# A change to a kernel

A Trainium2 kernel in raw Bass. Each change is traced through the code before it is run; then its result is given, and at the end why.

## The inputs

From the reference program:

~~~python
kernel_name = 'mk_conv_preact_d4_conv_nhwc32_r2_df3bb2'
~~~

The reference program's inputs, by name, type and shape:

~~~text
x: float32 [32, 32, 32, 32]
L0_conv_weight: float32 [1, 32, 32, 32, 32, 9]
L0_conv_bias_p: float32 [1, 32, 32, 32]
L0_conv_gamma: float32 [32]
L0_conv_beta: float32 [32]
L1_conv_weights: float32 [32, 32, 32, 32, 3, 3]
L2_conv_weight: float32 [1, 32, 32, 32, 32, 9]
L2_conv_bias_p: float32 [1, 32, 32, 32]
L2_conv_gamma: float32 [32]
L2_conv_beta: float32 [32]
L3_conv_weight: float32 [32, 32, 560, 32]
L3_conv_idx_a: int32 [496]
L3_conv_idx_b: int32 [496]
~~~

## The kernel

This version passes the check below. Parts that the changes do not touch are left out, as marked.

~~~python
from contextlib import ExitStack
import concourse.bass as bass
from concourse import mybir
F32 = mybir.dt.float32
F16 = mybir.dt.float16
BF16 = mybir.dt.bfloat16
I32 = mybir.dt.int32
ALU = mybir.AluOpType
ACT = mybir.ActivationFunctionType
X = mybir.AxisListType.X
P = 128
B = C = H = W = 32
G = 4
V = 32 // G
U = 32
ROW = V * B
STATE = U * ROW
TAPS = 3
# ... lines 19 to 28 stand in the diff
GN_EPS = 1e-5
BN_EPS = 1e-5
HALF_SCALE = 1024.0
PAIRS = W * (W - 1) // 2
FEATS = 2 * W + PAIRS
FT = 5
FP = FEATS // FT
C4 = 4
NK = V * C // C4
POS = G * C4
FCOL = POS * B
W3CHUNK = FT * POS * W
def build(nc, x, w_conv, bias, gamma_beta, w_mix, mats, sel_rows, sel_index, is_linear, out):
    ctx = ExitStack()
    with ctx:
        def sb(name, shape, dt):
            return ctx.enter_context(nc.sbuf_tensor(name, shape, dt))
        def sem(name):
            return ctx.enter_context(nc.semaphore(name))
        def sems(name, n):
            return [sem(f"{name}{i}") for i in range(n)]
        state_a = sb("state_a", [P, STATE], F32)
        state_b = sb("state_b", [P, STATE], F32)
# ... lines 52 to 76 stand in the diff
        linear = sb("linear", [FP, FT], F32)
        parts = work[0:KC, :].bitcast(BF16).rearrange("p (g n) -> p g n", g=G)
        feats = [state_b[0:FP, n * FT * FCOL:(n + 1) * FT * FCOL].rearrange("p (t n) -> p t n", t=FT) for n in range(2)]
        xn = [state_b[:, i * 1024:(i + 1) * 1024] for i in range(V)]
        thirds = signs[:, :, :].bitcast(BF16).rearrange("p s (k n) -> p s k n", k=3)
        left = state_b[0:FP, 7168:7168 + 2 * FCOL].rearrange("p (s n) -> p s n", s=2)
# ... lines 83 to 90 stand in the diff
        w_in = sems("w_in", RING)
        signs_made = sem("signs_made")
        abs_made = sem("abs_made")
        conv_done = sem("conv_done")
        bank_free = sem("bank_free")
        window_in = sems("window_in", 2)
# ... lines 97 to 102 stand in the diff
        norm_made = sems("norm_made", 3)
# ... lines 104 to 113 stand in the diff
        relu_total = sems("relu_total", 2)
        inverse = sem("inverse")
        root = sem("root")
        dve_chain = sem("dve_chain")
        act_chain = sem("act_chain")
        transposed = sem("transposed")
        t_hi = sem("t_hi")
        t_rest = sem("t_rest")
        t_mid = sem("t_mid")
        t_lo = sem("t_lo")
        parts_out = sems("parts_out", 2)
        parts_in = sem("parts_in")
        gathered = sem("gathered")
        left_made = sem("left_made")
        feats_made = sem("feats_made")
        mixed = sem("mixed")
        result_made = sem("result_made")
        out_sem = sem("out_sem")
        block = ctx.enter_context(nc.Block())
        states = [(state_a, state_b), (state_a, state_b), (state_b, state_a)]
        def rows(t, c):
            return t[:, c * CU * ROW:(c + 1) * CU * ROW]
        @block.sync
        def _(sp):
            def load_weights(layer, u, slot):
                if layer < 3:
                    sp.dma_start(wring[0:KC, slot, :], w_conv[layer][u]).then_inc(w_in[slot], 16)
# ... lines 141 to 155 stand in the diff
            zi = zeros.bitcast(I32)
            for edge in (0, PAD - 1):
                sp.dma_start(image[:, edge, :, :].rearrange("c v b -> c (v b)"), zi).then_inc(border_in, 16)
                sp.dma_start(image[:, 1:PAD - 1, edge, :],
                             zi[:, 0:U * B].rearrange("c (u b) -> c u b", u=U)).then_inc(border_in, 16)
            sp.wait_ge(border_in, 64)
            for layer in range(3):
# ... lines 163 to 181 stand in the diff
                    else:
                        sp.wait_ge(signs_made, U * (layer // 2) + u + 1)
                        sp.wait_ge(abs_made, U * (layer // 2) + u + 1)
                with sp.Fori(0, U // RING - 1) as it:
                    for s in range(RING):
                        slot_used(it * RING + s)
                        load_weights(layer, it * RING + s + RING, s)
                        if s % 2:
                            sp.wait_ge(conv_done, it * RING + (U * layer + s + 1))
# ... lines 191 to 194 left out
            def load_mix(k, slot):
                sp.wait_ge(mixed, k + (1 - RING))
                load_weights(3, k, slot)
            for i in range(V):
                n = i % 2
                sp.wait_ge(t_lo, i + 1)
                sp.dma_start(parts_dram[:, :, :, i, :].rearrange("g w k n -> (g w) k n"),
                             thirds[:, n, :, :]).then_inc(parts_out[n], 16)
                sp.wait_ge(parts_out[n], 16 * (i // 2 + 1))
                for k in range(3):
                    sp.dma_start(parts[k * W:(k + 1) * W, :, i * C * B:(i + 1) * C * B],
                                 parts_dram[:, :, k, i, :].rearrange("g w n -> w g n")).then_inc(parts_in, 16)
            with sp.Fori(1, NK // RING) as it:
                for s in range(RING):
                    load_mix(it * RING + s, s)
# ... lines 210 to 216 stand in the diff
                pool.dma_start(dst, src).then_inc(consts_in, 16)
            with pool.Fori(0, NK // 4) as it:
# ... lines 219 to 225 stand in the diff
            def link(ins):
                chain[0] += 1
                ins.then_inc(act_chain, 1)
            def square(layer):
# ... lines 230 to 275 stand in the diff
                act.activation(norm[:, i * 1024:(i + 1) * 1024], state_a[:, i * 1024:(i + 1) * 1024],
                               ACT.Square).then_inc(squares[3], 1)
            take_root(rstd[:, 0:B], tmp_a[:, 0:B], 6)
            for i in range(V):
                n = i % 2
                act.wait_ge(xn_made[3], i + 1)
                if i >= 2:
                    act.wait_ge(parts_out[n], 16 * (i // 2))
                act.activation(thirds[:, n, 0, :], xn[i], ACT.Copy).then_inc(t_hi, 1)
                act.wait_ge(t_rest, i + 1)
                act.activation(thirds[:, n, 1, :], xn[i], ACT.Copy).then_inc(t_mid, 1)
            with act.Fori(0, NK // 2) as it:
                for g in range(2 * FT):
                    act.wait_ge(gathered, it * (2 * FT) + g + 1)
                    act.activation(left[:, g % 2, :], psum[0:FP, 2 + g % 2, :], ACT.Copy).then_inc(left_made, 1)
        @block.vector
        def _(dve):
            chain = [0]
            def link(ins):
                chain[0] += 1
                ins.then_inc(dve_chain, 1)
                dve.wait_ge(dve_chain, chain[0])
            def inverse_root(out, var, tmp, eps, nth):
                link(dve.tensor_scalar(var, var, eps, None, ALU.add))
                dve.reciprocal(tmp, var).then_inc(inverse, 1)
                dve.wait_ge(root, nth)
                link(dve.tensor_tensor(tmp, out, out, ALU.mult))
                link(dve.tensor_tensor(tmp, tmp, var, ALU.mult))
# ... lines 304 to 313 stand in the diff
                return t.rearrange("p (u k b) -> p u b k", u=U // 2, b=B)
            for layer in range(3):
# ... lines 316 to 369 stand in the diff
                        with dve.Fori(0, V // RING) as half:
                            for s in range(RING):
                                dve.wait_ge(conv_done, half * RING + (U * layer + wg * V + s + 1))
                                for g in range(G):
                                    res = scratch[g * C:(g + 1) * C, bass.ds((half * RING + (wg * V + s)) * ROW, ROW)]
# ... lines 375 to 424 stand in the diff
                dve.tensor_reduce(sc[:, 13:14], relu_sums[:, :], X, ALU.add).then_inc(relu_red[m], 1)
                dve.wait_ge(relu_total[m], 1)
                link(dve.tensor_scalar(sc[:, 14:15], psum[:, 4, 24:25], 1.0 / (BN_COUNT * C), None, ALU.mult))
                for c in range(NCHUNK):
                    dve.scalar_tensor_tensor(rows(st, c), rows(scratch, c), sc[:, 14:15], rows(st, c),
                                             ALU.mult, ALU.add).then_inc(state_done[layer], 1)
            dve.wait_ge(state_done[2], NCHUNK)
            old = state_b[:, :].rearrange("p (w i b) -> p i b w", w=W, b=B)
            for i in range(V):
# ... lines 434 to 447 stand in the diff
            m_op, r_op = (t.unsqueeze(1).to_broadcast([P, C, B]) for t in (mn, rs))
            for i in range(V + 2):
                if i < V:
                    t = xn[i].rearrange("p (c b) -> p c b", b=B)
                    link(dve.tensor_tensor(t, state_a[:, i * 1024:(i + 1) * 1024].rearrange("p (c b) -> p c b", b=B),
                                           m_op, ALU.subtract))
                    dve.tensor_tensor(t, t, r_op, ALU.mult).then_inc(xn_made[3], 1)
                if 1 <= i <= V:
                    dve.wait_ge(xn_made[3], i)
                    dve.wait_ge(t_hi, i)
                    dve.tensor_tensor(xn[i - 1], xn[i - 1], thirds[:, (i - 1) % 2, 0, :], ALU.subtract).then_inc(t_rest, 1)
                if i >= 2:
                    dve.wait_ge(t_rest, i - 1)
                    dve.wait_ge(t_mid, i - 1)
                    dve.tensor_tensor(thirds[:, i % 2, 2, :], xn[i - 2], thirds[:, i % 2, 1, :],
                                      ALU.subtract).then_inc(t_lo, 1)
            def products(k, n):
                for t in range(FT):
                    dve.wait_ge(left_made, k * FT + (t + 1))
                    dve.scalar_tensor_tensor(feats[n][:, t, :], psum[0:FP, 4 + (n * FT + t) % 2, :], linear[:, t:t + 1],
                                             left[:, (n * FT + t) % 2, :], ALU.add, ALU.mult).then_inc(feats_made, 1)
# ... lines 469 to 475 stand in the diff
                add_result(it * 2, 0)
                products(it * 2 + 2, 0)
                add_result(it * 2 + 1, 1)
            products(NK - 1, 1)
            add_result(NK - 2, 0)
# ... lines 481 to 523 stand in the diff
                    continue
# ... lines 525 to 540 stand in the diff
                for side in range(2):
                    last = pe.matmul(psum[0:FP, 2 + 2 * side + bank, :], sel[:, side, t * FP:(t + 1) * FP], cols,
                                     start=True, stop=True)
# ... lines 544 to 556 stand in the diff
                n = s % 2
                pe.wait_ge(w_in[s], fill)
                for t in range(FT):
                    if ahead:
                        pe.wait_ge(feats_made, k * FT + (FT + t - 1))
# ... lines 562 to 574 left out
def _rearranged(np, inputs):
    x = inputs["x"]
    xs = x.reshape(B, C, H, G, V).transpose(3, 1, 2, 4, 0).reshape(P, STATE)
# ... lines 578 to 584 stand in the diff
    b2 = inputs["L2_conv_bias_p"].reshape(C, G, V, W).transpose(1, 0, 3, 2).reshape(P, U * V)
    gb = np.stack([np.tile(inputs[n], G) for n in
                   ("L0_conv_gamma", "L0_conv_beta", "L2_conv_gamma", "L2_conv_beta")], axis=1)
    w3 = inputs["L3_conv_weight"].reshape(C // C4, C4, G, V, FT, FP, W)
    w3 = w3.transpose(3, 0, 5, 4, 1, 2, 6).reshape(NK, FP, W3CHUNK)
    p = np.arange(P)
    mats = np.stack([p[:, None] // C == p // C, np.ones((P, P), bool), p[:, None] % C == p % C,
# ... lines 592 to 615 left out
~~~

## The check

Each version is built for the chip and then run in the instruction-level simulator with its race detector on. The run must end, and the outputs must be finite and agree with the reference within bounds. A version can fail by a data race, a semaphore race, a deadlock, NaN or inf, wrong values, a read of memory that it has not written, or a refusal by the build. The simulator fills memory that was never written with NaN and refuses most reads of bytes that still belong to an earlier tile.

## Change 1, to the kernel above

~~~diff
--- before.py
+++ after.py
@@ -19,10 +19,10 @@
 KC = TAPS * C
 CHUNK = V * G * TAPS * C
 PAD = U + 2
-SLOTS = V + 2
 UC = 2
 RING = 4
-NCHUNK = 4
+ACT_ABS = 512
+NCHUNK = 8
 CU = U // NCHUNK
 GN_COUNT = C * H * 2
 BN_COUNT = B * H * W
@@ -52,25 +52,28 @@
         work = sb("work", [P, 2 * STATE], F32)
         norm = work[:, 0:STATE]
         norm16 = norm.bitcast(F16)
-        WIN = G * UC * SLOTS * B
+        WIN = UC * PAD * B
         window = [work[0:KC, STATE + n * WIN:STATE + (n + 1) * WIN] for n in range(2)]
-        zeros = work[0:C, STATE:STATE + PAD * B]
-        sel_i = work[0:KC, 0:2 * FEATS].bitcast(I32).rearrange("p (s n) -> p s n", s=2)
+        SPARE = STATE + 2 * WIN
+        zeros = work[0:C, SPARE:SPARE + PAD * B]
+        sel_i = work[0:KC, SPARE + PAD * B:SPARE + PAD * B + 2 * FEATS].bitcast(I32).rearrange("p (s n) -> p s n", s=2)
         wring = sb("wring", [P, RING, CHUNK], F32)
         signs = sb("signs", [P, 2, CHUNK], F16)
         bias_sb = [sb(f"bias{m}", [P, U * V], F32) for m in range(2)]
         gb_sb = sb("gb_sb", [P, 4], F32)
         mats_sb = sb("mats_sb", [P, 4, P], F32)
         in_quadrant, everywhere, same_channel, same_pair = (mats_sb[:, n, :] for n in range(4))
-        red = sb("red", [P, 2, 512], F32)
-        mean = sb("mean", [P, 512], F32)
-        rstd = sb("rstd", [P, 512], F32)
-        tmp_a = sb("tmp_a", [P, 512], F32)
-        tmp_b = sb("tmp_b", [P, 512], F32)
-        abs_sums = sb("abs_sums", [P, U], F32)
+        stats = sb("stats", [P, 6, 512], F32)
+        red = stats[:, 0:2, :]
+        mean, rstd, tmp_a, tmp_b = (stats[:, n, :] for n in range(2, 6))
+        u_sums = stats[:, 0:2, :].rearrange("p s n -> p (s n)")
+        u_squares = stats[:, 2:4, :].rearrange("p s n -> p (s n)")
+        u_squared = [tmp_a[:, 0:ROW], tmp_b[:, 0:ROW]]
+        abs_sums = sb("abs_sums", [P, 2 * U], F32)
+        row_sums = sb("row_sums", [P, U * V], F32)
+        square_sums = sb("square_sums", [P, U], F32)
         abs_sum = sb("abs_sum", [P, 1], F32)
-        sc = sb("sc", [P, 16], F32)
-        bst = sb("bst", [P, STATE // 512, 6], F32)
+        sc = sb("sc", [P, 32], F32)
         relu_sums = sb("relu_sums", [P, NCHUNK], F32)
         sel = sb("sel", [KC, 2, FEATS], BF16)
         row_id = sb("row_id", [KC, 1], F32)
@@ -83,8 +86,9 @@
         psum = ctx.enter_context(nc.psum_tensor("psum", [P, 8, 512], F32))
         image = nc.dram_tensor("image", (C, PAD, PAD, B), I32, kind="Internal").ap()
         parts_dram = nc.dram_tensor("parts_dram", (G, W, 3, V, C * B), BF16, kind="Internal").ap()
-        x_in = sem("x_in")
+        x_in = sems("x_in", NCHUNK)
         consts_in = sem("consts_in")
+        mats_in = sem("mats_in")
         zeros_set = sem("zeros_set")
         border_in = sem("border_in")
         sel_made = sem("sel_made")
@@ -97,6 +101,7 @@
         image_in = [sems(f"image_in{l}_", NCHUNK) for l in range(3)]
         squares = sems("squares", 4)
         gn_red = sems("gn_red", 4)
+        gn_acc = sems("gn_acc", 4)
         gn_sums = sems("gn_sums", 4)
         xn_made = sems("xn_made", 4)
         hi_made = sems("hi_made", 3)
@@ -104,10 +109,12 @@
         state_done = sems("state_done", 4)
         abs_red = sems("abs_red", 2)
         abs_total = sems("abs_total", 2)
-        bn_mean_in = sems("bn_mean_in", 2)
-        bn_mean = sems("bn_mean", 2)
-        bn_var_in = sems("bn_var_in", 2)
-        bn_var = sems("bn_var", 2)
+        rows_summed = sem("rows_summed")
+        rows_squared = sem("rows_squared")
+        u_row_squared = sem("u_row_squared")
+        u_row_summed = sem("u_row_summed")
+        bn_sums_in = sems("bn_sums_in", 2)
+        bn_sums = sems("bn_sums", 2)
         bn_affine = sems("bn_affine", 2)
         relu_made = sems("relu_made", 2)
         relu_red = sems("relu_red", 2)
@@ -141,15 +148,13 @@
                 else:
                     sp.dma_start(wring[0:FP, slot, 0:W3CHUNK], w_mix[u]).then_inc(w_in[slot], 16)
             def load_window(n, u):
-                dst = window[n].bitcast(I32).rearrange("p (g u n) -> p g u n", g=G, u=UC)
                 for tap in range(TAPS):
-                    src = image[:, bass.ds(u + tap, UC), :, :]
-                    for g in range(G):
-                        sp.dma_start(dst[tap * C:(tap + 1) * C, g, :, :],
-                                     src[:, :, g * V:g * V + SLOTS, :].rearrange("c u s b -> c u (s b)")
-                                     ).then_inc(window_in[n], 16)
+                    sp.dma_start(window[n][tap * C:(tap + 1) * C, :].bitcast(I32),
+                                 image[:, bass.ds(u + tap, UC), :, :].rearrange("c u v b -> c (u v b)")
+                                 ).then_inc(window_in[n], 16)
             for c in range(NCHUNK):
-                sp.dma_start(rows(state_a, c), rows(x, c)).then_inc(x_in, 16)
+                sp.dma_start(rows(state_a, c), rows(x, c)).then_inc(x_in[c], 16)
+            sp.dma_start(mats_sb[:, :, :], mats).then_inc(mats_in, 16)
             for s in range(RING):
                 load_weights(0, s, s)
             sp.wait_ge(zeros_set, 1)
@@ -163,19 +168,21 @@
                 ni = norm.bitcast(I32).rearrange("p (u n) -> p u n", u=U)
                 if layer:
                     for n in range(2):
-                        sp.wait_ge(window_in[n], 16 * TAPS * G * 8 * layer)
+                        sp.wait_ge(window_in[n], 16 * TAPS * 8 * layer)
+                    sp.wait_ge(conv_done, U * layer)
                 for c in range(NCHUNK):
                     sp.wait_ge(norm_made[layer], c + 1)
                     for g in range(G):
                         sp.dma_start(image[:, 1 + c * CU:1 + (c + 1) * CU, 1 + g * V:1 + (g + 1) * V, :]
                                      .rearrange("c u v b -> c u (v b)"),
                                      ni[g * C:(g + 1) * C, c * CU:(c + 1) * CU, :]).then_inc(image_in[layer][c], 16)
-                for c in range(NCHUNK):
+                    if c == 1:
+                        for d in range(2):
+                            sp.wait_ge(image_in[layer][d], 16 * G)
+                        load_window(0, 0)
+                        load_window(1, UC)
+                for c in range(2, NCHUNK):
                     sp.wait_ge(image_in[layer][c], 16 * G)
-                if layer:
-                    sp.wait_ge(conv_done, U * layer)
-                load_window(0, 0)
-                load_window(1, UC)
                 def slot_used(u):
                     if layer == 1:
                         sp.wait_ge(conv_done, U * layer + u + 1)
@@ -210,7 +217,7 @@
         @block.gpsimd
         def _(pool):
             pool.memset(zeros, 0.0).then_inc(zeros_set, 1)
-            for n, (dst, src) in enumerate([(mats_sb[:, :, :], mats), (gb_sb[:, :], gamma_beta),
+            for n, (dst, src) in enumerate([(gb_sb[:, :], gamma_beta),
                                             (bias_sb[0][:, :], bias[0]), (bias_sb[1][:, :], bias[1]),
                                             (sel_i, sel_index), (row_id[:, :], sel_rows),
                                             (linear[:, :], is_linear)]):
@@ -219,7 +226,7 @@
                 pool.wait_ge(result_made, it * 4 + 4)
                 pool.dma_start(out[:, bass.ds(it * 512, 512)], state_a[:, bass.ds(it * 512, 512)]).then_inc(out_sem, 16)
             pool.wait_ge(out_sem, 16 * (NK // 4))
-        CONSTS = 16 * 7
+        CONSTS = 16 * 6
         @block.scalar
         def _(act):
             chain = [0]
@@ -230,46 +237,65 @@
                 st, scratch = states[layer]
                 for c in range(NCHUNK):
                     if layer == 0:
-                        act.wait_ge(x_in, 64)
+                        act.wait_ge(x_in[c], 16)
                     else:
-                        act.wait_ge(*(state_done[0], c + 1) if layer == 1 else (bank_free, RING + 2 * U))
+                        act.wait_ge(state_done[0], c + 1)
                     act.activation(rows(scratch, c), rows(st, c), ACT.Square).then_inc(squares[layer], 1)
             def take_root(out, inv, nth):
                 act.wait_ge(inverse, nth)
                 act.activation(out, inv, ACT.Sqrt).then_inc(root, 1)
             for layer in range(3):
                 st, scratch = states[layer]
-                square(layer)
+                if layer < 2:
+                    square(layer)
                 n_stat = ROW if layer < 2 else 512
                 take_root(rstd[:, 0:n_stat], tmp_a[:, 0:n_stat], 2 * layer + 1 - layer // 2)
                 if layer == 1:
+                    with act.Fori(0, U // 2) as it:
+                        for s in range(2):
+                            act.wait_ge(bank_free, it * 2 + (RING + U * layer + s + 1))
+                            act.wait_ge(u_row_summed, it * 2 + s)
+                            act.activation(u_squared[s], scratch[:, bass.ds((it * 2 + s) * ROW, ROW)],
+                                           ACT.Square).then_inc(u_row_squared, 1)
                     continue
                 m = layer // 2
                 hi = norm16.rearrange("p (u v k b) -> p u v k b", u=U, v=V, k=2)[:, :, :, 0, :]
                 t = scratch[:, :].rearrange("p (u v b) -> p u v b", u=U, v=V)
                 for c in range(NCHUNK):
                     act.wait_ge(xn_made[layer], c + 1)
-                    for h in range(2):
-                        us = slice(c * CU + h * CU // 2, c * CU + (h + 1) * CU // 2)
-                        act.activation(hi[:, us], t[:, us], ACT.Copy).then_inc(hi_made[layer], 1)
-                for u in range(2):
+                    us = slice(c * CU, (c + 1) * CU)
+                    act.activation(hi[:, us], t[:, us], ACT.Copy).then_inc(hi_made[layer], 1)
+                def take_signs(u, col, s):
+                    if m or s or not isinstance(u, int):
+                        act.wait_ge(signs_made, u + U * m)
+                    act.activation(tmp_a[0:KC, 0:ACT_ABS], wring[0:KC, s, CHUNK - ACT_ABS:CHUNK], ACT.Abs,
+                                   accum_out=abs_sums[0:KC, col])
+                    act.activation(signs[0:KC, s % 2, :], wring[0:KC, s, :], ACT.Sign).then_inc(signs_made, 1)
+                def square_row(u, col):
+                    if m or not isinstance(u, int) or u:
+                        act.wait_ge(rows_squared, u + U * m)
+                    act.wait_ge(bank_free, u + (RING + U * layer + 1))
+                    act.activation(tmp_b[:, 0:ROW], scratch[:, bass.ds(u * ROW, ROW)], ACT.Square,
+                                   accum_out=square_sums[:, col]).then_inc(rows_squared, 1)
+                for u in range(RING):
                     act.wait_ge(w_in[u], 16 * (8 * layer + 1))
-                    if m:
-                        act.wait_ge(conv_done, U * layer)
-                    act.activation(signs[0:KC, u, :], wring[0:KC, u, :], ACT.Sign).then_inc(signs_made, 1)
-                for u in range(2, RING):
-                    act.wait_ge(w_in[u], 16 * (8 * layer + 1))
-                    act.wait_ge(conv_done, U * layer + u - 1)
-                    act.activation(signs[0:KC, u % 2, :], wring[0:KC, u, :], ACT.Sign).then_inc(signs_made, 1)
+                    if u >= 2 or m:
+                        act.wait_ge(conv_done, U * layer + max(u - 1, 0))
+                    take_signs(u, slice(U + u, U + u + 1), u)
+                    if u >= 2:
+                        square_row(u - 2, slice(u - 2, u - 1))
                 with act.Fori(1, U // RING) as it:
                     for s in range(RING):
                         act.wait_ge(w_in[s], it * 16 + 16 * (8 * layer + 1))
                         act.wait_ge(conv_done, it * RING + (U * layer + s - 1))
-                        act.activation(signs[0:KC, s % 2, :], wring[0:KC, s, :], ACT.Sign).then_inc(signs_made, 1)
+                        take_signs(it * RING + s, bass.ds(it * RING + (U + s), 1), s)
+                        square_row(it * RING + (s - 2), bass.ds(it * RING + (s - 2), 1))
+                for u in range(U - 2, U):
+                    square_row(u, slice(u, u + 1))
                 take_root(sc[:, 11:12], sc[:, 15:16], 2 + 3 * m)
-                act.wait_ge(bn_affine[m], 2)
                 for c in range(NCHUNK):
-                    act.activation(rows(scratch, c), rows(scratch, c), ACT.Relu, scale=sc[:, 4:5], bias=sc[:, 5:6],
+                    act.wait_ge(bn_affine[m], c + 1)
+                    act.activation(rows(scratch, c), rows(scratch, c), ACT.Relu,
                                    accum_out=relu_sums[:, c:c + 1]).then_inc(relu_made[m], 1)
             for i in range(V):
                 act.wait_ge(transposed, i + 1)
@@ -304,10 +330,6 @@
                 link(dve.tensor_scalar(tmp, tmp, -0.5, 1.5, ALU.mult, ALU.add))
                 link(dve.tensor_tensor(out, out, tmp, ALU.mult))
             dve.memset(sc[:, :], 0.0).then_inc(bank_free, RING)
-            dve.wait_ge(consts_in, CONSTS)
-            for side in range(2):
-                dve.tensor_scalar(sel[:, side, :], sel_i[:, side, :], row_id[:, 0:1], None,
-                                  ALU.is_equal).then_inc(sel_made, 1)
             def pairs_of_v(t):
                 return t.rearrange("p (u r) -> p r u", r=ROW)
             def pairs_of_u(t):
@@ -316,54 +338,48 @@
                 st, scratch = states[layer]
                 by_v = layer < 2
                 n_stat = ROW if by_v else 512
-                def reduce(side, t):
-                    if by_v:
-                        dve.tensor_reduce(red[:, side, 0:ROW], pairs_of_v(t), X, ALU.add).then_inc(gn_red[layer], 1)
-                    else:
-                        dve.tensor_reduce(red[:, side, :].rearrange("p (u b) -> p u b", b=B), pairs_of_u(t), X,
-                                          ALU.add).then_inc(gn_red[layer], 1)
-                if layer == 0:
-                    dve.wait_ge(x_in, 64)
-                elif layer == 1:
-                    dve.wait_ge(state_done[0], NCHUNK)
-                else:
-                    dve.wait_ge(bank_free, RING + 2 * U)
-                reduce(0, st[:, :])
-                dve.wait_ge(squares[layer], NCHUNK)
-                reduce(1, scratch[:, :])
+                mn, rs, ta, tb = (t[:, 0:n_stat] for t in (mean, rstd, tmp_a, tmp_b))
+                if by_v:
+                    dve.wait_ge(squares[layer], NCHUNK)
+                    dve.tensor_reduce(red[:, 1, 0:ROW], pairs_of_v(scratch[:, :]), X, ALU.add).then_inc(gn_red[layer], 1)
+                    dve.wait_ge(gn_acc[layer], 1)
+                    dve.tensor_copy(red[:, 0, 0:ROW], psum[:, 4, 0:ROW]).then_inc(gn_red[layer], 1)
                 dve.wait_ge(gn_sums[layer], 1)
-                sums = psum[:, 4, 0:n_stat]
-                sums2 = psum[:, 5, 0:n_stat]
-                mn, rs, ta, tb = (t[:, 0:n_stat] for t in (mean, rstd, tmp_a, tmp_b))
-                link(dve.tensor_scalar(mn, sums, 1.0 / GN_COUNT, None, ALU.mult))
+                sums = psum[:, 5, 0:n_stat]
+                sums2 = psum[:, 6, 0:n_stat]
+                link(dve.tensor_scalar(mn, sums, 1.0 / GN_COUNT / (C if by_v else 1), None, ALU.mult))
                 link(dve.tensor_tensor(ta, mn, mn, ALU.mult))
                 link(dve.scalar_tensor_tensor(tb, sums2, 1.0 / GN_COUNT, ta, ALU.mult, ALU.subtract))
                 inverse_root(rs, tb, ta, GN_EPS, 2 * layer + 1 - layer // 2)
                 if layer != 1:
                     link(dve.tensor_scalar(rs, rs, HALF_SCALE, None, ALU.mult))
                 dst = norm if layer == 1 else scratch
-                for c in range(NCHUNK):
-                    if by_v:
-                        view = [rows(t, c).rearrange("p (u r) -> p u r", r=ROW) for t in (st, dst)]
-                        m_op, r_op = (t.unsqueeze(1).to_broadcast([P, CU, ROW]) for t in (mn, rs))
-                    else:
-                        view = [rows(t, c).rearrange("p (u k b) -> p u k b", u=CU // 2, b=B) for t in (st, dst)]
-                        m_op, r_op = (t[:, c * CU // 2 * B:(c + 1) * CU // 2 * B].rearrange("p (u b) -> p u b", b=B)
-                                      .unsqueeze(2).to_broadcast([P, CU // 2, 2 * V, B]) for t in (mn, rs))
-                    link(dve.tensor_tensor(view[1], view[0], m_op, ALU.subtract))
-                    dve.tensor_tensor(view[1], view[1], r_op, ALU.mult).then_inc(
-                        norm_made[1] if layer == 1 else xn_made[layer], 1)
-                if layer != 1:
-                    halves = norm16.rearrange("p (u v k b) -> p u v k b", u=U, v=V, k=2)
-                    t = scratch[:, :].rearrange("p (u v b) -> p u v b", u=U, v=V)
-                    for c in range(NCHUNK):
-                        dve.wait_ge(xn_made[layer], c + 1)
-                        dve.wait_ge(hi_made[layer], 2 * (c + 1))
-                        for h in range(2):
-                            us = slice(c * CU + h * CU // 2, c * CU + (h + 1) * CU // 2)
-                            last = dve.tensor_tensor(halves[:, us, :, 1, :], t[:, us], halves[:, us, :, 0, :],
-                                                     ALU.subtract)
-                        last.then_inc(norm_made[layer], 1)
+                halves = norm16.rearrange("p (u v k b) -> p u v k b", u=U, v=V, k=2)
+                t4 = scratch[:, :].rearrange("p (u v b) -> p u v b", u=U, v=V)
+                for c in range(NCHUNK + 1):
+                    if c < NCHUNK:
+                        if by_v:
+                            view = [rows(t, c).rearrange("p (u r) -> p u r", r=ROW) for t in (st, dst)]
+                            m_op, r_op = (t.unsqueeze(1).to_broadcast([P, CU, ROW]) for t in (mn, rs))
+                        else:
+                            view = [rows(t, c).rearrange("p (u k b) -> p u k b", u=CU // 2, b=B) for t in (st, dst)]
+                            m_op, r_op = (t[:, c * CU // 2 * B:(c + 1) * CU // 2 * B]
+                                          .rearrange("p (u b) -> p u b", b=B)
+                                          .unsqueeze(2).to_broadcast([P, CU // 2, 2 * V, B]) for t in (mn, rs))
+                        link(dve.tensor_tensor(view[1], view[0], m_op, ALU.subtract))
+                        dve.tensor_tensor(view[1], view[1], r_op, ALU.mult).then_inc(
+                            norm_made[1] if layer == 1 else xn_made[layer], 1)
+                    if c and layer != 1:
+                        us = slice((c - 1) * CU, c * CU)
+                        dve.wait_ge(xn_made[layer], c)
+                        dve.wait_ge(hi_made[layer], c)
+                        dve.tensor_tensor(halves[:, us, :, 1, :], t4[:, us], halves[:, us, :, 0, :],
+                                          ALU.subtract).then_inc(norm_made[layer], 1)
+                if layer == 0:
+                    dve.wait_ge(consts_in, CONSTS)
+                    for side in range(2):
+                        dve.tensor_scalar(sel[:, side, :], sel_i[:, side, :], row_id[:, 0:1], None,
+                                          ALU.is_equal).then_inc(sel_made, 1)
                 if layer == 1:
                     src = st[:, :].rearrange("p (h v b) -> p h v b", h=H, b=B)
                     for wg in range(G):
@@ -375,50 +391,72 @@
                                     old = src[wg * C:(wg + 1) * C, g * V:(g + 1) * V, bass.ds(half * RING + s, 1), :]
                                     last = dve.tensor_tensor(
                                         res.rearrange("p (v b) -> p v b", b=B),
-                                        psum[g * C:(g + 1) * C, s, 0:ROW].rearrange("p (v b) -> p v b", b=B),
+                                        psum[g * C:(g + 1) * C, s % 2 * 2:s % 2 * 2 + 2, :].rearrange(
+                                            "p k (v g b) -> p (k v) g b", g=G, b=B)[:, :, g, :],
                                         old.rearrange("p v o b -> p v (o b)"), ALU.add)
                                 last.then_inc(bank_free, 1)
+                                u = half * RING + (wg * V + s)
+                                res = scratch[:, bass.ds(u * ROW, ROW)].rearrange("p (v b) -> p b v", b=B)
+                                dve.wait_ge(bank_free, half * RING + (RING + U * layer + wg * V + s + 1))
+                                dve.tensor_reduce(u_sums[:, bass.ds(u * B, B)], res, X, ALU.add)
+                                dve.wait_ge(u_row_squared, half * RING + (wg * V + s + 1))
+                                dve.tensor_reduce(u_squares[:, bass.ds(u * B, B)],
+                                                  u_squared[s % 2].rearrange("p (v b) -> p b v", b=B),
+                                                  X, ALU.add).then_inc(u_row_summed, 1)
                     continue
                 m = layer // 2
+                bias_sq = tmp_b[:, ROW:2 * ROW]
+                dve.wait_ge(consts_in, CONSTS)
+                link(dve.tensor_tensor(bias_sq, bias_sb[m][:, :], bias_sb[m][:, :], ALU.mult))
+                link(dve.tensor_reduce(sc[:, 16:17], bias_sb[m][:, :], X, ALU.add))
+                link(dve.tensor_reduce(sc[:, 17:18], bias_sq, X, ALU.add))
                 with dve.Fori(0, U // RING) as it:
                     for s in range(RING):
+                        u = it * RING + s
                         dve.wait_ge(w_in[s], it * 16 + 16 * (8 * layer + 1))
-                        dve.tensor_reduce(abs_sums[0:KC, bass.ds(it * RING + s, 1)], wring[0:KC, s, :], X, ALU.add,
+                        dve.tensor_reduce(abs_sums[0:KC, bass.ds(u, 1)], wring[0:KC, s, 0:CHUNK - ACT_ABS], X, ALU.add,
                                           apply_absolute_value=True).then_inc(abs_made, 1)
                         dve.wait_ge(conv_done, it * RING + (U * layer + s + 1))
                         dve.tensor_reduce(
-                            scratch[:, bass.ds((it * RING + s) * ROW, ROW)].rearrange("p (v b) -> p v b", b=B),
+                            scratch[:, bass.ds(u * ROW, ROW)].rearrange("p (v b) -> p v b", b=B),
                             psum[:, s, :].rearrange("p (v k b) -> p v b k", k=2, b=B), X, ALU.add
                         ).then_inc(bank_free, 1)
+                        dve.wait_ge(bank_free, it * RING + (RING + U * layer + s + 1))
+                        dve.tensor_reduce(row_sums[:, bass.ds(u * V, V)],
+                                          scratch[:, bass.ds(u * ROW, ROW)].rearrange("p (v b) -> p v b", b=B),
+                                          X, ALU.add).then_inc(rows_summed, 1)
                 dve.wait_ge(abs_made, U * (m + 1))
+                dve.wait_ge(signs_made, U * (m + 1))
                 dve.tensor_reduce(abs_sum[0:KC, :], abs_sums[0:KC, :], X, ALU.add).then_inc(abs_red[m], 1)
+                dve.wait_ge(rows_summed, U * (m + 1))
+                link(dve.tensor_tensor(bias_sq, row_sums[:, :], bias_sb[m][:, :], ALU.mult))
+                link(dve.tensor_reduce(sc[:, 18:19], bias_sq, X, ALU.add))
+                link(dve.tensor_reduce(sc[:, 19:20], row_sums[:, :], X, ALU.add))
+                dve.wait_ge(rows_squared, U * (m + 1))
+                link(dve.tensor_reduce(sc[:, 20:21], square_sums[:, :], X, ALU.add))
+                link(dve.tensor_scalar(sc[:, 21:22], sc[:, 18:19], 2.0, None, ALU.mult))
+                link(dve.tensor_scalar(sc[:, 22:24], sc[:, 16:18], float(B), None, ALU.mult))
                 dve.wait_ge(abs_total[m], 1)
                 link(dve.tensor_scalar(sc[:, 0:1], psum[:, 4, 0:1], 1.0 / (KC * U * CHUNK) / HALF_SCALE, None, ALU.mult))
-                dve.wait_ge(bank_free, RING + U * (layer + 1))
+                link(dve.scalar_tensor_tensor(sc[:, 2:3], sc[:, 19:20], sc[:, 0:1], sc[:, 22:23], ALU.mult, ALU.add))
+                link(dve.scalar_tensor_tensor(sc[:, 24:25], sc[:, 20:21], sc[:, 0:1], sc[:, 21:22], ALU.mult, ALU.add))
+                dve.scalar_tensor_tensor(sc[:, 3:4], sc[:, 24:25], sc[:, 0:1], sc[:, 23:24], ALU.mult,
+                                         ALU.add).then_inc(bn_sums_in[m], 1)
+                dve.wait_ge(bn_sums[m], 1)
+                link(dve.tensor_scalar(sc[:, 6:8], psum[:, 4, 8:10], 1.0 / BN_COUNT, None, ALU.mult))
+                link(dve.tensor_tensor(sc[:, 8:9], sc[:, 6:7], sc[:, 6:7], ALU.mult))
+                link(dve.tensor_tensor(sc[:, 10:11], sc[:, 7:8], sc[:, 8:9], ALU.subtract))
+                inverse_root(sc[:, 11:12], sc[:, 10:11], sc[:, 15:16], BN_EPS, 2 + 3 * m)
+                link(dve.tensor_tensor(sc[:, 4:5], sc[:, 11:12], gb_sb[:, 2 * m:2 * m + 1], ALU.mult))
+                link(dve.tensor_tensor(sc[:, 12:13], sc[:, 4:5], sc[:, 6:7], ALU.mult))
+                link(dve.tensor_tensor(sc[:, 5:6], gb_sb[:, 2 * m + 1:2 * m + 2], sc[:, 12:13], ALU.subtract))
+                link(dve.tensor_tensor(sc[:, 25:26], sc[:, 4:5], sc[:, 0:1], ALU.mult))
+                offset = tmp_b[:, 0:ROW]
+                link(dve.tensor_scalar(offset, bias_sb[m][:, :], sc[:, 4:5], sc[:, 5:6], ALU.mult, ALU.add))
                 for c in range(NCHUNK):
                     y = rows(scratch, c).rearrange("p (r b) -> p r b", b=B)
-                    bs = bias_sb[m][:, c * CU * V:(c + 1) * CU * V].unsqueeze(2).to_broadcast([P, CU * V, B])
-                    link(dve.scalar_tensor_tensor(y, y, sc[:, 0:1], bs, ALU.mult, ALU.add))
-                    n = CU * ROW // 512
-                    for q in range(n):
-                        last = dve.bn_stats(bst[:, c * n + q, :], scratch[:, (c * n + q) * 512:(c * n + q + 1) * 512])
-                        if c == NCHUNK - 1 and q == n - 1:
-                            link(last)
-                dve.bn_aggr(sc[:, 2:4], bst[:, :, :].rearrange("p n s -> p (n s)")).then_inc(bn_mean_in[m], 1)
-                dve.wait_ge(bn_mean_in[m], 1)
-                dve.wait_ge(bn_mean[m], 1)
-                link(dve.tensor_scalar(sc[:, 6:7], psum[:, 4, 8:9], 1.0 / G, None, ALU.mult))
-                link(dve.tensor_tensor(sc[:, 7:8], sc[:, 2:3], sc[:, 6:7], ALU.subtract))
-                link(dve.tensor_tensor(sc[:, 8:9], sc[:, 7:8], sc[:, 7:8], ALU.mult))
-                dve.tensor_tensor(sc[:, 9:10], sc[:, 8:9], sc[:, 3:4], ALU.add).then_inc(bn_var_in[m], 1)
-                dve.wait_ge(bn_var[m], 1)
-                link(dve.tensor_scalar(sc[:, 10:11], psum[:, 4, 16:17], 1.0 / G, None, ALU.mult))
-                inverse_root(sc[:, 11:12], sc[:, 10:11], sc[:, 15:16], BN_EPS, 2 + 3 * m)
-                dve.tensor_tensor(sc[:, 4:5], sc[:, 11:12], gb_sb[:, 2 * m:2 * m + 1], ALU.mult).then_inc(bn_affine[m], 1)
-                dve.wait_ge(bn_affine[m], 1)
-                link(dve.tensor_tensor(sc[:, 12:13], sc[:, 4:5], sc[:, 6:7], ALU.mult))
-                dve.tensor_tensor(sc[:, 5:6], gb_sb[:, 2 * m + 1:2 * m + 2], sc[:, 12:13],
-                                  ALU.subtract).then_inc(bn_affine[m], 1)
+                    off = offset[:, c * CU * V:(c + 1) * CU * V].unsqueeze(2).to_broadcast([P, CU * V, B])
+                    dve.scalar_tensor_tensor(y, y, sc[:, 25:26], off, ALU.mult, ALU.add).then_inc(bn_affine[m], 1)
                 for c in range(NCHUNK):
                     dve.wait_ge(relu_made[m], c + 1)
                     link(dve.tensor_scalar(rows(scratch, c), rows(scratch, c), 0.0, None, ALU.is_gt))
@@ -434,14 +472,14 @@
                 dve.transpose(state_a[:, i * 1024:(i + 1) * 1024].rearrange("p (c b) -> p b c", b=B),
                               old[:, i]).then_inc(transposed, 1)
             dve.wait_ge(transposed, V)
-            dve.tensor_reduce(red[:, 0, 0:B], state_a[:, :].rearrange("p (r b) -> p b r", b=B), X,
-                              ALU.add).then_inc(gn_red[3], 1)
             dve.wait_ge(squares[3], V)
             dve.tensor_reduce(red[:, 1, 0:B], norm.rearrange("p (r b) -> p b r", b=B), X,
                               ALU.add).then_inc(gn_red[3], 1)
+            dve.wait_ge(gn_acc[3], 1)
+            link(dve.tensor_reduce(red[:, 0, 0:B], psum[:, 4, :].rearrange("p (c b) -> p b c", b=B), X, ALU.add))
             dve.wait_ge(gn_sums[3], 1)
             mn, rs, ta, tb = (t[:, 0:B] for t in (mean, rstd, tmp_a, tmp_b))
-            link(dve.tensor_scalar(mn, psum[:, 4, 0:B], 1.0 / GN_COUNT, None, ALU.mult))
+            link(dve.tensor_scalar(mn, red[:, 0, 0:B], 1.0 / GN_COUNT, None, ALU.mult))
             link(dve.tensor_tensor(ta, mn, mn, ALU.mult))
             link(dve.scalar_tensor_tensor(tb, psum[:, 5, 0:B], 1.0 / GN_COUNT, ta, ALU.mult, ALU.subtract))
             inverse_root(rs, tb, ta, GN_EPS, 6)
@@ -469,7 +507,12 @@
             def add_result(k, n):
                 dve.wait_ge(mixed, k + 1)
                 res = state_a[:, bass.ds(k * 128, 128)]
-                dve.tensor_tensor(res, psum[:, 6 + n, 0:C4 * B], res, ALU.add).then_inc(result_made, 1)
+                for g in range(G):
+                    q = slice(g * C, (g + 1) * C)
+                    out_g = res[q, :].rearrange("p (c b) -> p c b", b=B)
+                    last = dve.tensor_tensor(
+                        out_g, psum[q, 6 + n, :].rearrange("p (c g b) -> p c g b", g=G, b=B)[:, :, g, :], out_g, ALU.add)
+                last.then_inc(result_made, 1)
             products(0, 0)
             with dve.Fori(0, NK // 2 - 1) as it:
                 products(it * 2 + 1, 1)
@@ -481,43 +524,68 @@
             add_result(NK - 1, 1)
         @block.tensor
         def _(pe):
-            pe.wait_ge(consts_in, CONSTS)
-            pe.wait_ge(sel_made, 2)
+            pe.wait_ge(mats_in, 16)
             for layer in range(3):
                 st, scratch = states[layer]
                 by_v = layer < 2
-                pe.wait_ge(gn_red[layer], 2)
+                if by_v:
+                    for u in range(U):
+                        if u % CU == 0:
+                            if layer:
+                                pe.wait_ge(state_done[0], u // CU + 1)
+                            else:
+                                pe.wait_ge(x_in[u // CU], 16)
+                        last = pe.matmul(psum[:, 4, 0:ROW], in_quadrant, st[:, u * ROW:(u + 1) * ROW],
+                                         start=(u == 0), stop=(u == U - 1))
+                    last.then_inc(gn_acc[layer], 1)
+                    pe.wait_ge(gn_red[layer], 2)
+                else:
+                    pe.wait_ge(u_row_summed, U)
                 for side in range(2):
-                    if by_v:
-                        for t in range(2):
+                    for t in range(2):
+                        if by_v:
                             r = red[:, side, 0:ROW].rearrange("p (q t b) -> p q t b", t=2, b=B)[:, :, t:t + 1, :]
-                            last = pe.matmul(psum[:, 4 + side, 0:ROW], in_quadrant,
+                            last = pe.matmul(psum[:, 5 + side, 0:ROW], in_quadrant,
                                              r.to_broadcast([P, V // 2, 2, B]), start=(t == 0), stop=(t == 1))
-                    else:
-                        last = pe.matmul(psum[:, 4 + side, :], everywhere, red[:, side, :], start=True, stop=True)
+                        else:
+                            r = (u_sums, u_squares)[side].rearrange("p (u t b) -> p u t b", t=2, b=B)[:, :, t, :]
+                            last = pe.matmul(psum[:, 5 + side, :], everywhere, r, start=(t == 0), stop=(t == 1))
                 last.then_inc(gn_sums[layer], 1)
                 binary = layer != 1
                 cols = 2 * B if binary else B
                 with pe.Fori(0, U // RING) as it:
                     for s in range(RING):
                         if s % UC == 0:
-                            pe.wait_ge(window_in[s // UC], it * (16 * TAPS * G) + 16 * TAPS * G * (8 * layer + 1))
+                            pe.wait_ge(window_in[s // UC], it * (16 * TAPS) + 16 * TAPS * (8 * layer + 1))
                         if binary:
                             pe.wait_ge(signs_made, it * RING + (U * (layer // 2) + s + 1))
                             wt = signs[0:KC, s % 2, :]
                         else:
                             pe.wait_ge(w_in[s], it * 16 + 16 * (8 * layer + 1))
                             wt = wring[0:KC, s, :]
-                        wt = wt.rearrange("p (v g t o) -> p v g t o", v=V, g=G, t=TAPS)
                         win = window[s // UC].bitcast(F16) if binary else window[s // UC]
-                        win = win.rearrange("p (g u s n) -> p g u s n", g=G, u=UC, s=SLOTS)
-                        pe.wait_ge(bank_free, it * RING + (U * layer + s + 1))
-                        for v in range(V):
-                            for t in range(TAPS):
-                                for g in range(G):
-                                    last = pe.matmul(psum[g * C:(g + 1) * C, s, v * cols:(v + 1) * cols],
-                                                     wt[:, v, g, t, :], win[:, g, s % UC, v + t, :],
-                                                     start=(v == 0 and t == 0), stop=(v == V - 1 and t == TAPS - 1),
+                        win = win.rearrange("p (u v n) -> p u v n", u=UC, v=PAD)[:, s % UC, :, :]
+                        if binary:
+                            wt = wt.rearrange("p (v g t o) -> p v g t o", v=V, g=G, t=TAPS)
+                            pe.wait_ge(bank_free, it * RING + (U * layer + s + 1))
+                            for v in range(V):
+                                for t in range(TAPS):
+                                    for g in range(G):
+                                        last = pe.matmul(psum[g * C:(g + 1) * C, s, v * cols:(v + 1) * cols],
+                                                         wt[:, v, g, t, :], win[:, g * V + v + t, :],
+                                                         start=(v == 0 and t == 0), stop=(v == V - 1 and t == TAPS - 1),
+                                                         skip_group_check=True)
+                        else:
+                            wt = wt.rearrange("p (v t m) -> p v t m", v=V, t=TAPS)
+                            pe.wait_ge(bank_free, it * RING + (RING + U * layer + s - 1))
+                            for v in range(V):
+                                for t in range(TAPS):
+                                    bank = s % 2 * 2 + v // (V // 2)
+                                    col = v % (V // 2) * G * cols
+                                    last = pe.matmul(psum[:, bank, col:col + G * cols], wt[:, v, t, :],
+                                                     win[:, v + t:v + t + (G - 1) * V + 1:V, :],
+                                                     start=(v % (V // 2) == 0 and t == 0),
+                                                     stop=(v % (V // 2) == V // 2 - 1 and t == TAPS - 1),
                                                      skip_group_check=True)
                         last.then_inc(conv_done, 1)
                 if not binary:
@@ -525,16 +593,19 @@
                 m = layer // 2
                 pe.wait_ge(abs_red[m], 1)
                 pe.matmul(psum[:, 4, 0:1], everywhere[0:KC, :], abs_sum[0:KC, :], start=True, stop=True).then_inc(abs_total[m], 1)
-                pe.wait_ge(bn_mean_in[m], 1)
-                pe.matmul(psum[:, 4, 8:9], same_channel, sc[:, 2:3], start=True, stop=True).then_inc(bn_mean[m], 1)
-                pe.wait_ge(bn_var_in[m], 1)
-                pe.matmul(psum[:, 4, 16:17], same_channel, sc[:, 9:10], start=True, stop=True).then_inc(bn_var[m], 1)
+                pe.wait_ge(bn_sums_in[m], 1)
+                pe.matmul(psum[:, 4, 8:10], same_channel, sc[:, 2:4], start=True, stop=True).then_inc(bn_sums[m], 1)
                 pe.wait_ge(relu_red[m], 1)
                 pe.matmul(psum[:, 4, 24:25], everywhere, sc[:, 13:14], start=True, stop=True).then_inc(relu_total[m], 1)
-            pe.wait_ge(gn_red[3], 2)
-            for side in range(2):
-                last = pe.matmul(psum[:, 4 + side, 0:B], same_pair, red[:, side, 0:B], start=True, stop=True)
-            last.then_inc(gn_sums[3], 1)
+            for i in range(V):
+                pe.wait_ge(transposed, i + 1)
+                for h in range(2):
+                    last = pe.matmul(psum[:, 4, :], same_pair, state_a[:, (2 * i + h) * 512:(2 * i + h + 1) * 512],
+                                     start=(i == 0 and h == 0), stop=(i == V - 1 and h == 1))
+            last.then_inc(gn_acc[3], 1)
+            pe.wait_ge(gn_red[3], 1)
+            pe.matmul(psum[:, 5, 0:B], same_pair, red[:, 1, 0:B], start=True, stop=True).then_inc(gn_sums[3], 1)
+            pe.wait_ge(sel_made, 2)
             def gather(k, n, t):
                 cols = parts[:, :, bass.ds(k * (C4 * B), C4 * B)]
                 bank = (n * FT + t) % 2
@@ -544,13 +615,12 @@
                 last.then_inc(gathered, 1)
             def mix(k, n, slot, t):
                 pe.wait_ge(feats_made, k * FT + (t + 1))
-                wt = wring[0:FP, slot, 0:W3CHUNK].rearrange("p (t c g o) -> p t c g o", t=FT, c=C4, g=G)
+                wt = wring[0:FP, slot, 0:W3CHUNK].rearrange("p (t c m) -> p t c m", t=FT, c=C4)
+                f = feats[n][:, t, :].rearrange("p (g c b) -> p c g b", g=G, c=C4)
                 for c in range(C4):
-                    for g in range(G):
-                        last = pe.matmul(psum[g * C:(g + 1) * C, 6 + n, c * B:(c + 1) * B], wt[:, t, c, g, :],
-                                         feats[n][:, t, (g * C4 + c) * B:(g * C4 + c + 1) * B],
-                                         start=(t == 0 and c == 0), stop=(t == FT - 1 and c == C4 - 1),
-                                         skip_group_check=True)
+                    last = pe.matmul(psum[:, 6 + n, c * G * B:(c + 1) * G * B], wt[:, t, c, :], f[:, c, :, :],
+                                     start=(t == 0 and c == 0), stop=(t == FT - 1 and c == C4 - 1),
+                                     skip_group_check=True)
                 if t == FT - 1:
                     last.then_inc(mixed, 1)
             def step(k, s, fill, ahead=True):
@@ -578,7 +648,7 @@
     w0 = inputs["L0_conv_weight"].reshape(C, C, H, G, V, TAPS, TAPS)
     w0 = w0.transpose(2, 5, 1, 4, 3, 6, 0).reshape(U, KC, CHUNK)
     w1 = inputs["L1_conv_weights"].reshape(G, V, W, C, C, TAPS, TAPS)
-    w1 = w1.transpose(2, 5, 4, 1, 0, 6, 3).reshape(U, KC, CHUNK)
+    w1 = w1.transpose(2, 5, 4, 1, 6, 0, 3).reshape(U, KC, CHUNK)
     w2 = inputs["L2_conv_weight"].reshape(C, C, G, V, W, TAPS, TAPS)
     w2 = w2.transpose(4, 6, 1, 3, 2, 5, 0).reshape(U, KC, CHUNK)
     b0 = inputs["L0_conv_bias_p"].reshape(C, H, G, V).transpose(2, 0, 1, 3).reshape(P, U * V)
~~~

### Trace

1. Hunks in order.
- Constants: SLOTS goes, ACT_ABS=512, NCHUNK 4→8, so CU=4.
- SBUF: WIN=2·34·32=2176; zeros and sel_i move to SPARE; red, mean, rstd, tmp_a and tmp_b become views of `stats`; u_sums, u_squares, row_sums and square_sums are new; bst goes; sc widens to 32.
- Semaphores: x_in per chunk, mats_in, gn_acc, rows_*, u_row_*, bn_sums*.
- SP: one window DMA per tap, mats load, windows 0 and 1 loaded after image chunk 1.
- Pool: six constants.
- ACT: Abs and row squares with accum_out, layer 1 squares, Relu without scale.
- DVE: statistics, interleaved normalisation, BN from sums.
- PE: gn_acc in bank 4, sums in banks 5 and 6, 128-row layer 1 matmuls, layer 3 sum, merged mix.
- Host: w1 axes.

2. Is there space? Bytes per partition: states 65536, work 65536, wring 49152, signs 12288, bias 2048, gb 16, mats 2048, stats 12288, abs_sums 256, row_sums 1024, square_sums 128, abs_sum 4, sc 128, relu_sums 32, sel 2240, row_id 4, linear 20: 212748. The SBUF page of the Trainium skill gives 224−16, about 208 KiB. That leaves very little; rounding the four odd tiles up to 32 adds 84. It fits, narrowly. Inside work: SPARE=8192+4352=12544, zeros end at 13632, sel_i ends at 14752, below 16384. None of these ranges overlaps another.

3. Can a window load read image rows not yet written? Chunks 0 and 1 write image rows 1..8. `load_window(0, 0)` reads rows 0..3 and `load_window(1, UC)` rows 2..5. The loop over d waits 16·G on both chunks, and border_in 64 precedes. Later chunks write rows 9 and up. Rows for u≥4 are loaded after `for c in range(2, NCHUNK)`. In layers 1 and 2, `sp.wait_ge(conv_done, U * layer)` now stands before any image write, so old windows are finished. Window counts: 8 fills × 3 DMAs × 16 matches `16 * TAPS * 8 * layer` and PE's `it * (16 * TAPS)`.

4. Does sel_i or x lose a wait? CONSTS=96 for six entries; DVE waits before sel, PE waits sel_made before gather. mats is read by PE only, after mats_in. DVE reads state_a in layer 0 after squares[0]=8, and ACT waited x_in[c] for each; gn_acc carries the same order.

5. GN for layers 0 and 1. PE sums 32 rows with in_quadrant into bank 4; DVE copies to red[0]; the second in_quadrant multiplies by 32; the scale is `1.0 / GN_COUNT / C`. This balances. gn_red reaches 2 (reduce, copy). Layer 1's first write of bank 4 waits state_done[0], after DVE's linked read of column 24.

6. Interleaved normalisation: at c, DVE raises xn_made to c+1, then needs hi_made c; ACT raises hi_made c after xn_made c. c=0 skips, c=8 performs only the last subtraction. norm_made reaches 8. No cycle.

7. Layer 0 convolution, ACT. u=0: no waits on itself, Abs into tmp_a, column 32, Sign. u=2: conv_done≥1, signs_made≥2, column 34, then square_row(0) with bank_free≥5; the memset gives 4 and row 0 makes 5. it=1,s=0: u=4, conv_done≥3, square row 2 into column 2. it=7,s=3: u=31, column 63, row 29; the tail does 30 and 31. conv u needs sign u only, and DVE does not wait for ACT inside this loop, so no deadlock. Slot refill waits signs_made and abs_made; Abs precedes Sign on ACT. The final reduction covers 64 columns and waits both counters. 2560+512=3072 weights counted once.

8. Does tmp scratch collide? ACT uses tmp_b[0:256], DVE bias_sq uses [256:512]. offset reuses [0:256] after rows_squared U·(m+1). tmp_a is written by ACT after xn_made=8, past every DVE read of ta.

9. BN algebra with z the raw sum and a=sc0: sc2=aΣz+BΣb; sc24=aΣz²+2Σ(z·b), sc3=a·sc24+BΣb². same_channel adds 4 partitions of 8192 values, over BN_COUNT 32768. sc25=γ'·a, offset=γ'·b+shift, so Relu needs no scale. row_sums index u·V+v agrees with the bias. Every scalar operand read is preceded by link. bn_affine reaches 8 and ACT waits c+1.

10. Layer 1 matmul. Weight columns are (g o): `transpose(2, 5, 4, 1, 6, 0, 3)` gives (v t g o) as PE slices it. The moving slice at v=7,t=2 is slots 9,17,25,33, inside 34. Bank s%2·2+v//4, column (v%4)·128, at most 512. start at each bank's first product clears the bits of all four quadrants, and later columns overwrite first, as the PSUM page says. DVE takes diagonal g from strides 512 and 128; four v steps of 128 make 512, so (k v) merges. Bank reuse: u waits bank_free≥35+u, which row u−2 supplies (36+u−1). u=0 needs 35, already passed, and its banks 0 and 1 were freed by rows 28 and 29.

11. Layer 1 sums. DVE row u: bank_free 36+u+1, reduce into u_sums, wait u_row_squared≥u+1. ACT row u waits the same bank_free and u_row_summed≥u. u=0: 37 and 0; u=31: 68 and 31. It alternates without a cycle, and u_squared[s] is free. u_sums overlays red, which PE finished before gn_sums[1]. u_squares overlays mean and rstd: the last multiply by rstd precedes on DVE, and rows 16 and up, which reach rstd, need windows loaded after all norm_made[1]. The u_sums reduce has no increment; the following reduce on the same strict FIFO queue carries it, as `last` did for groups of writes. Is mean overwritten in layer 2 while PE reads? DVE and, through inverse, ACT wait gn_sums[2]. closed.

12. Layer 2 sums: 16 u-pairs × 32 columns, t=0 and 1 accumulated in banks 5 and 6, scale without C. That is the pair grouping pairs_of_u gave. inverse order 1,2,3,4,5,6 still matches.

13. Layer 3: 16 matmuls of 512 columns into bank 4, each after its transpose; reducing 16 c values gives sums per b. gn_red[3] gets one increment and PE waits 1. PE does gn_acc before waiting gn_red, and DVE increments gn_red before waiting gn_acc.

14. Mix: weight (g o) matches the unchanged w3 order; f is [c, g, b]; columns c·128. DVE reads diagonal g from one quadrant of PSUM. Bank 6+n for k follows feats_made of k, issued after add_result(k−2). Only `last` increments result_made.

15. Weighing: no fault found. The riskiest access is u_squares over mean and rstd together with the unincremented u_sums write, closed by `pe.wait_ge(u_row_summed, U)` and DVE's waits on bank_free; second is the narrow SBUF margin. The forecast is a pass.

Verdict before the run: it passes the check (chance of passing: 84 in 100).

### Result

The version passed the check.

## Why change 1 passed

A near version failed with a data race:

~~~text
RaceCondition: Single-core race (core 0)
WRITE(work) without proper synchronization with prior op WRITE(work) that updates consts_in to 64, but this WRITE only waited on consts_in >= 0. The prior op is SDMA packets on SWDGE queue 0 (qPoolDynamic) engines 0,1,2,3,4,5,6,7,8,9,10,11,12,13,14,15 (#3 on engine 0).
Prior Instruction I-617 :  PL DMACopy out=[dt.int32@work_set:[[16384, 96], [1, 1120]]] in=[dt.int32@in_index_set:[[1120, 96], [1, 1120]]] queue=qPoolDynamic mode=Copy oob_is_err=True cce_op=AluOpType.bypass single_packet=False ant_dge_precooked=False  update:S[consts_in]+=16
[cut]
~~~

From that version to this one:

~~~diff
--- before.py
+++ after.py
@@ -55,6 +55,7 @@
         WIN = UC * PAD * B
         window = [work[0:KC, STATE + n * WIN:STATE + (n + 1) * WIN] for n in range(2)]
-        zeros = work[0:C, STATE:STATE + PAD * B]
-        sel_i = work[0:KC, 0:2 * FEATS].bitcast(I32).rearrange("p (s n) -> p s n", s=2)
+        SPARE = STATE + 2 * WIN
+        zeros = work[0:C, SPARE:SPARE + PAD * B]
+        sel_i = work[0:KC, SPARE + PAD * B:SPARE + PAD * B + 2 * FEATS].bitcast(I32).rearrange("p (s n) -> p s n", s=2)
         wring = sb("wring", [P, RING, CHUNK], F32)
         signs = sb("signs", [P, 2, CHUNK], F16)
@@ -102,5 +103,4 @@
         gn_red = sems("gn_red", 4)
         gn_acc = sems("gn_acc", 4)
-        gn_acc_read = sems("gn_acc_read", 4)
         gn_sums = sems("gn_sums", 4)
         xn_made = sems("xn_made", 4)
@@ -267,8 +267,12 @@
                     act.activation(hi[:, us], t[:, us], ACT.Copy).then_inc(hi_made[layer], 1)
                 def take_signs(u, col, s):
+                    if m or s or not isinstance(u, int):
+                        act.wait_ge(signs_made, u + U * m)
                     act.activation(tmp_a[0:KC, 0:ACT_ABS], wring[0:KC, s, CHUNK - ACT_ABS:CHUNK], ACT.Abs,
                                    accum_out=abs_sums[0:KC, col])
                     act.activation(signs[0:KC, s % 2, :], wring[0:KC, s, :], ACT.Sign).then_inc(signs_made, 1)
                 def square_row(u, col):
+                    if m or not isinstance(u, int) or u:
+                        act.wait_ge(rows_squared, u + U * m)
                     act.wait_ge(bank_free, u + (RING + U * layer + 1))
                     act.activation(tmp_b[:, 0:ROW], scratch[:, bass.ds(u * ROW, ROW)], ACT.Square,
~~~

The place most easily broken is the new position of the wait on `consts_in`. Before the change, DVE ran `dve.wait_ge(consts_in, CONSTS)` ahead of layer 0's normalisation, so `sel_i` could share the first 1120 columns of `work` with `norm`: ACT's writes to `norm` follow `xn_made`, which DVE raised only later. The change moves that wait behind the normalisation loop. Now nothing orders Pool's load of `sel_i` before the first write of `norm`.

The line that keeps it right is `sel_i = work[0:KC, SPARE + PAD * B:SPARE + PAD * B + 2 * FEATS]`. It occupies columns 13632 to 14752, past `norm` (ends 8192), both windows (end 12544) and `zeros` (ends 13632).

The near version kept `work[0:KC, 0:2 * FEATS]`. Its message names I-617, a DMA of 96 by 1120 elements from the start of `work`, raising `consts_in` to 64, which fits the fourth constant. The other WRITE waited on `consts_in >= 0`. The message as printed does not name it; it is likely ACT's Copy into `hi`, since ACT waits only for `xn_made` there.

On a chip. No chip run of this version is shown, and a pass in the simulator leaves that open.

The trace in hindsight. The forecast was right. Step 2 decided it: it recounted the ranges inside `work` and ended with `sel_i` at 14752, clear of `norm`, both windows and `zeros`. Step 4 asked whether `sel_i` loses a wait but looked only at its readers; it never noted that the wait had moved behind the writes of `norm`, so the link between disjoint columns and the missing order was not drawn. Step 15 named a different access as the riskiest. The totals recount: 212748 bytes, and 84 more for the rounding. The pass settles the doubt about space, and in the simulator the one about the `u_sums` write without its own increment.

To carry over. When a wait on a constant's load moves later, list every write to the bytes that the load's destination shares, not just the constant's readers, and check that each is still ordered after the load or lies in other columns.
